# Three-layer graph network: relational, count-matrix and edge-message layers with checked fallback

A Trainium2 kernel in Tile, and a series of changes to it. Each change is traced through the code, then its result is given.

In `layer0` each of `d.NCH` chunks gathers up to 28 edge tiles into `G`; DVE builds one-hot tiles `S` and scales `G`, PE accumulates their products in `aps`, and DVE adds the sum into a 128-column window of `agg`. Between a chunk's products and that add, `count_group` handles five nodes at a time: SP loads 256 key rows into `kt`, DVE writes the one-hot tiles `hm` and `lm`, PE multiplies them into `cps`, and ScalarE copies the counts into the FP8 tile `C`. After 25 groups a block's `C` receives the identity, and `check()` sends it in parts to `Cd` while a ScalarE accumulator writes `cflag`. Tile supplies the semaphores and slot waits, and `manual_schedule` keeps DVE and SP in the written order. `flag` then reduces `cflag` into `bad`; `finish0`, `spread`, `layer2` and `finish2` follow, and `general()` runs only if `bad` is set.

## The inputs

The reference program's inputs, by name, type and shape:

~~~text
x: float32 [12500, 64]
src: int32 [412500]
dst: int32 [412500]
edge_attr_32: float32 [412500, 32]
edge_type_64: int32 [412500]
edge_weight1: float32 [412500, 1]
L0_gnn_basis: float32 [64, 64, 64]
L0_gnn_comp: float32 [64, 64]
L0_gnn_bias: float32 [64]
L0_gnn_res_w: float32 [64, 64]
L0_gnn_res_b: float32 [64]
L0_gnn_gamma: float32 [64]
L0_gnn_beta: float32 [64]
L1_gnn_W1: float32 [64, 128]
L1_gnn_b1: float32 [128]
L1_gnn_W2: float32 [128, 64]
L1_gnn_b2: float32 [64]
L2_gnn_mW1: float32 [160, 128]
L2_gnn_mb1: float32 [128]
L2_gnn_mW2: float32 [128, 64]
L2_gnn_mb2: float32 [64]
L2_gnn_uW1: float32 [128, 128]
L2_gnn_ub1: float32 [128]
L2_gnn_uW2: float32 [128, 64]
L2_gnn_ub2: float32 [64]
~~~

## The kernel

This version passes the check below. Parts that the changes do not touch are left out, as marked.

~~~python
from contextlib import ExitStack
import numpy as np
import concourse.bacc as bacc
import concourse.bass as bass
import concourse.tile as tile
from concourse import mybir
from concourse.bass_utils import run_bass_kernel_spmd
from concourse.masks import make_identity
F32 = mybir.dt.float32
F16 = mybir.dt.float16
BF16 = mybir.dt.bfloat16
I32 = mybir.dt.int32
F8 = mybir.dt.float8e4
AF = mybir.ActivationFunctionType
OP = mybir.AluOpType
AX = mybir.AxisListType
PSUM = bass.MemoryType.PSUM
DRAM = bass.MemoryType.DRAM
EPS = 1e-5
D = 64
R = 64
H = 128
DE = 32
BK = 125
CT = 28
UT = 14
RW = 643
GQ = 5
SB = 4
XS = 4096.0
BIG = 1 << 20
class Dims:
    def __init__(self, N, E):
        self.N, self.E = N, E
        self.NB = N // BK
        self.T = -(-E // 128)
        self.EP = self.T * 128
        self.NCH = -(-self.T // CT)
        self.TP = self.NCH * CT
        self.NR = -(-E // RW)
        self.KLR = max(self.EP, self.NR * RW) + 256
        self.GPB = BK // GQ
        self.NG = self.NB * self.GPB
        assert N % BK == 0 and self.NB % 4 == 0
    def tiles(self, c):
        return min(CT, self.T - c * CT)
FIRST = (
# ... lines 48 to 51 left out
WEIGHTS = (
# ... lines 53 to 71 left out
def pack(inp, spec):
    cols = []
    for _, w, rows in spec:
        c = np.zeros((128, w), np.float32)
        for r, v in rows(inp).items():
            c[r : r + v.shape[0]] = v
        cols.append(c)
    return np.concatenate(cols, axis=1)
def host_layout(inp, N, E):
    d = Dims(N, E)
    def pad(a, n, v):
        out = np.full((n,) + a.shape[1:], v, a.dtype)
        out[: a.shape[0]] = a
        return out
    def chunked(a, v):
        a = pad(a, d.EP, v)
        cols = []
        for c in range(d.NCH):
            n = d.tiles(c)
            s = c * CT * 128
            cols.append(a[s : s + n * 128].reshape(128, n))
        return pad(np.concatenate(cols, axis=1).T, d.TP, v).T
# ... lines 94 to 131 left out
    )
    return {k: np.ascontiguousarray(v) for k, v in a.items()}
class Gnn:
    def __init__(self, tc, N, E, ap, out, ctx, stop=None):
        self.tc, self.nc, self.d, self.ap, self.out = tc, tc.nc, Dims(N, E), ap, out
        self.ctx = ctx
        self.cp = ctx.enter_context(tc.tile_pool(name="cp", bufs=1))
        self.dr = ctx.enter_context(tc.tile_pool(name="dr", bufs=1, space=DRAM))
    def setup(self):
        nc, d, cp, dr, ap = self.nc, self.d, self.cp, self.dr, self.ap
        def const(name, shape, dt=F32):
            return cp.tile(shape, dt, name=name)
        self.ident = const("ident", [128, 128])
        make_identity(nc, self.ident)
        self.II = const("II", [128, D])
        nc.vector.tensor_add(self.II, self.ident[:, 0:D], self.ident[:, D:128])
        self.II2 = const("II2", [128, 2 * D])
        nc.vector.tensor_copy(self.II2[:, 0:D], self.II)
        nc.vector.tensor_copy(self.II2[:, D : 2 * D], self.II)
        self.iota = const("iota", [128, 128])
        nc.gpsimd.iota(
            self.iota, pattern=[[1, 128]], base=0, channel_multiplier=0,
            allow_small_or_imprecise_dtypes=True,
        )
        self.iota16 = const("iota16", [128, 512], F16)
        nc.gpsimd.iota(
            self.iota16, pattern=[[1, 512]], base=0, channel_multiplier=0,
            allow_small_or_imprecise_dtypes=True,
        )
        self.iotap = const("iotap", [128, 1])
        nc.gpsimd.iota(
            self.iotap, pattern=[[1, 1]], base=0, channel_multiplier=1,
            allow_small_or_imprecise_dtypes=True,
        )
        self.ones = const("ones", [128, 128])
        nc.vector.memset(self.ones, 1.0)
        self.ident8 = const("ident8", [128, 128], F8)
        nc.vector.tensor_copy(self.ident8, self.ident, saturate=False)
        self.m15 = const("m15", [128, 1])
        nc.vector.memset(self.m15, -15.0)
        def unpack(name, spec, eng):
            t = const(name, [128, sum(w for _, w, _ in spec)])
            eng.dma_start(t, ap[name])
            o = 0
            for n, w, _ in spec:
                setattr(self, n, t[:, o : o + w])
                o += w
        unpack("first", FIRST, nc.sync)
        unpack("weights", WEIGHTS, nc.scalar)
        self.compT, self.rw2 = self.compT[:D], self.rw2[:D]
        self.bias, self.mW2T, self.mb2, self.uW1b = (
            t[:D] for t in (self.bias, self.mW2T, self.mb2, self.uW1b)
        )
        self.Wc, self.uW1a = self.Wc[:DE], self.uW1a[: D + 1]
        self.Wm = const("Wm", [H, H])
        self.Wab = const("Wab", [D, 2 * H])
        nc.gpsimd.tensor_copy(self.Wab[:, 0:H], self.Wa[:D])
        nc.gpsimd.tensor_copy(self.Wab[:, H : 2 * H], self.Wb[:D])
        base_bi = const("base_bi", [128, d.NCH], I32)
        nc.scalar.dma_start(base_bi, ap["base"])
        self.base_bi, self.base_i = base_bi, base_bi[0:1, :]
        self.bp = const("bp", [128, d.NCH])
        nc.vector.tensor_scalar(self.bp, base_bi, self.iotap[:, 0:1], None, op0=OP.add)
        self.dl = const("dl", [128, d.TP])
        self.badcol = const("badcol", [128, 20])
        nc.vector.memset(self.badcol, 0.0)
        self.bad = const("bad", [1, 1], I32)
        self.deg = const("deg", [BK, d.NB])
        self.dinv = const("dinv", [BK, d.NB])
        self.din2 = const("din2", [BK, d.NB])
        self.dout2 = const("dout2", [BK, d.NB])
        self.cflag = const("cflag", [128, d.NB, GQ])
        self.rp5 = const("rp5", [1, d.NG], I32)
        self.zt = dr.tile([d.N * R, D], F32, name="zt")
        self.KL = dr.tile([d.KLR, 2], F32, name="KL")
        self.rpd = dr.tile([1, d.N + 128], F32, name="rpd")
        self.rp5d = dr.tile([1, d.NG], I32, name="rp5d")
        self.degd = dr.tile([1, d.N], F32, name="degd")
        self.Cd = [
            dr.tile([BK, SB, d.NB * BK], F8, name=f"Cd{b}") for b in range(d.NB // SB)
        ]
        self.dinvd = dr.tile([1, d.N], F32, name="dinvd")
        self.Pd = dr.tile([d.N, H], F32, name="Pd")
        self.Qd = dr.tile([d.N + 128, H], F32, name="Qd")
        self.x2Td = dr.tile([D, d.N], F32, name="x2Td")
        self.x2d = dr.tile([BK, d.NB * D], F32, name="x2d")
    def prep(self, pp, pool, rowp):
        nc, d, ap = self.nc, self.d, self.ap
        NB = d.NB
        rfi = pool.tile([BK, d.NR], I32, name="rfi")
        nc.scalar.dma_start(rfi, ap["rf"][0:1, :].to_broadcast([BK, d.NR]))
        rff = pool.tile([BK, d.NR], F32, name="rff")
        nc.vector.tensor_copy(rff, rfi)
        nval = pool.tile([BK, NB], F32, name="nval")
# ... lines 226 to 229 left out
        m = pool.tile([BK, NB], F32, name="m")
        scr = pool.tile([BK, max(RW, d.NR)], BF16, name="scr")
        for b in range(NB):
            nc.vector.tensor_scalar(
                scr[:, : d.NR], rff, nval[:, b : b + 1], None, op0=OP.is_lt, op1=OP.add,
                accum_out=m[:, b : b + 1],
            )
            if b % 4 == 3:
                yield
        ridx = pool.tile([BK, NB], I32, name="ridx")
        nc.vector.tensor_scalar(ridx, m, 1.0, 0.0, op0=OP.subtract, op1=OP.max)
        cnt = pool.tile([BK, NB], F32, name="cnt")
        for b in range(NB):
            rif = rowp.tile([BK, RW], F32, name="rif", bufs=3)
# ... lines 244 to 247 left out
            nc.vector.tensor_scalar(
                scr[:, :RW], rif, nval[:, b : b + 1], None, op0=OP.is_lt, op1=OP.add,
                accum_out=cnt[:, b : b + 1],
            )
            if b % 4 == 3:
                yield
        rp = pool.tile([BK, NB], F32, name="rp")
        nc.vector.scalar_tensor_tensor(rp, ridx, float(RW), cnt, op0=OP.mult, op1=OP.add)
        pt = pp.tile([128, 128], F32, name="pt")
        nc.tensor.matmul(pt[:NB, :BK], rp, self.ident[:BK, :BK], start=True, stop=True)
        rpT = pool.tile([NB, BK], F32, name="rpT")
        nc.vector.tensor_copy(rpT, pt[:NB, :BK])
        rpTi = pool.tile([NB, d.GPB], I32, name="rpTi")
        nc.vector.tensor_copy(rpTi, rpT[:, 0::GQ])
        nc.sync.dma_start(self.rp5d.rearrange("o (b g) -> (o b) g", g=d.GPB), rpTi)
        nc.sync.dma_start(self.rp5, self.rp5d)
        nc.sync.dma_start(self.rpd[:, 0 : d.N].rearrange("o (b p) -> (o b) p", p=BK), rpT)
        ce = pool.tile([1, 128], F32, name="ce")
        nc.vector.memset(ce, float(d.E))
        nc.sync.dma_start(self.rpd[:, d.N :], ce)
        rpn = pool.tile([NB, BK], F32, name="rpn")
        nc.sync.dma_start(rpn, self.rpd[:, 1 : d.N + 1].rearrange("o (b p) -> (o b) p", p=BK))
        gs = pool.tile([NB, d.GPB], F32, name="gs")
        nc.vector.tensor_sub(gs, rpn[:, GQ - 1 :: GQ], rpT[:, 0::GQ])
        degT = pool.tile([NB, BK], F32, name="degT")
        nc.vector.tensor_sub(degT, rpn, rpT)
# ... lines 274 to 276 left out
        nc.vector.tensor_scalar(gs, gs, 256.0, None, op0=OP.is_gt)
        nc.vector.tensor_reduce(self.badcol[:NB, 0:1], gs, axis=AX.X, op=OP.max)
        bn = pool.tile([1, d.NCH], I32, name="bn")
        nc.scalar.dma_start(bn, ap["basex"])
        bdf = pool.tile([1, d.NCH], F32, name="bdf")
        nc.vector.tensor_sub(bdf, bn, self.base_i)
        nc.vector.tensor_scalar(bdf, bdf, 127.0, None, op0=OP.is_gt)
        nc.vector.tensor_reduce(self.badcol[0:1, 1:2], bdf, axis=AX.X, op=OP.max)
    def flag(self, pp, pool):
        nc = self.nc
        nc.vector.tensor_reduce(self.badcol[:, 2:3], self.cflag.rearrange("p b i -> p (b i)"), axis=AX.X, op=OP.max)
        bc = pool.tile([128, 1], F32, name="bc")
        nc.vector.tensor_reduce(bc, self.badcol, axis=AX.X, op=OP.max)
        nc.vector.tensor_scalar(bc, bc, 1.0, None, op0=OP.min)
        pt = pp.tile([128, 128], F32, name="pt")
        nc.tensor.matmul(pt[:1, :1], bc, self.ones[:, 0:1], start=True, stop=True)
        nc.vector.tensor_scalar(self.bad, pt[:1, :1], 1.0, None, op0=OP.min)
    def beside_table(self, pp, pool, rowp):
# ... lines 295 to 298 left out
        for t0 in range(0, d.TP, q):
# ... lines 300 to 303 left out
            s = rowp.tile([128, q], I32, name="es")
            e = rowp.tile([128, q], I32, name="ee")
            t = rowp.tile([128, q], I32, name="ed")
# ... lines 307 to 320 left out
    def make_dinv(self, pool, pp, degT):
        nc, NB = self.nc, self.d.NB
        nc.sync.dma_start(self.degd.rearrange("o (b p) -> (o b) p", p=BK), degT)
        pt = pp.tile([128, 128], F32, name="pt")
        nc.tensor.matmul(pt[:BK, :NB], degT, self.ident[:NB, :NB], start=True, stop=True)
        nc.vector.tensor_copy(self.deg, pt[:BK, :NB])
        dgT = pool.tile([NB, BK], F32, name="dgT")
# ... lines 328 to 331 left out
        dg = pool.tile([BK, NB], F32, name="dg")
# ... lines 333 to 335 left out
        mx = pool.tile([BK, 2], F32, name="mx")
        nc.vector.tensor_reduce(mx[:, 0:1], dg, axis=AX.X, op=OP.max)
        nc.vector.tensor_reduce(mx[:, 1:2], self.dinv, axis=AX.X, op=OP.max)
        pt = pp.tile([128, 128], F32, name="pt")
        nc.tensor.matmul(pt[:2, :BK], mx, self.ident[:BK, :BK], start=True, stop=True)
        mr = pool.tile([2, 1], F32, name="mr")
        nc.vector.tensor_reduce(mr, pt[:2, :BK], axis=AX.X, op=OP.max)
        mb = pool.tile([2, 128], F32, name="mb")
        nc.vector.tensor_copy(mb, mr[:, 0:1].to_broadcast([2, 128]))
        sq = pool.tile([128, H], F32, name="sq")
        fr = pool.tile([128, 3], F32, name="fr")
# ... lines 347 to 352 left out
        pt = pp.tile([128, 128], F32, name="pt")
        nc.tensor.matmul(pt[:, 0:3], self.ones, fr, start=True, stop=True)
        nc.tensor.matmul(pt[:, 4:6], mb, self.ident[:2, :2], start=True, stop=True)
        b = pool.tile([128, 6], F32, name="bnd")
        nc.scalar.activation(b[:, 0:3], pt[:, 0:3], AF.Sqrt)
        nc.vector.tensor_copy(b[:, 4:6], pt[:, 4:6])
        t = pool.tile([128, 1], F32, name="bt")
# ... lines 360 to 365 left out
        r = pool.tile([128, 1], F32, name="br")
# ... lines 367 to 369 left out
    def keys(self, pool):
# ... lines 371 to 373 left out
        for i in range(-(-d.T // q)):
            a, b = i * q, min(d.T, (i + 1) * q)
            n = b - a
            s = pool.tile([128, q], I32, name="ks", bufs=1)
            nc.scalar.dma_start(s[:, :n], ap["src_n"][:, a:b])
            t = pool.tile([128, q], I32, name="kd", bufs=1)
            nc.scalar.dma_start(t[:, :n], ap["dst_n"][:, a:b])
            u = pool.tile([128, q], I32, name="kx", bufs=1)
            nc.scalar.dma_start(u[:, :n], ap["dstx_n"][:, a:b])
            hi = pool.tile([128, q], I32, name="khi", bufs=1)
# ... lines 384 to 386 left out
            kl = pool.tile([128, q, 2], F32, name="kkl", bufs=1)
# ... lines 388 to 394 left out
            f = pool.tile([128, q], F32, name="kf", bufs=1)
# ... lines 396 to 400 left out
        kp = pool.tile([128, pw, 2], F32, name="kp", bufs=1)
        nc.vector.memset(kp, float(1 << 22))
        full = npad // pw
        nc.scalar.dma_start(
            self.KL[d.EP : d.EP + full * pw, :].rearrange("(p t) v -> p t v", t=pw), kp[:full]
        )
        rest = npad - full * pw
        if rest:
            nc.scalar.dma_start(
                self.KL[d.EP + full * pw :, :].rearrange("(p t) v -> p t v", t=rest), kp[:1, :rest]
            )
    def rel_weights(self, pool, zp, pp):
        nc, d, ap = self.nc, self.d, self.ap
        M1 = self.M1 = pool.tile([2 * D, R, D], BF16, name="M1")
        M3 = self.M3 = pool.tile([2 * D, R, D], BF16, name="M3w")
        lo, up = slice(0, D), slice(D, 2 * D)
        for q in range(8):
            bas = zp.tile([R, 8, 2 * D], F32, name="bas")
            (nc.sync if q % 2 else nc.scalar).dma_start(
                bas.rearrange("b o i -> b (o i)"), self.ap["basis"][:, 1024 * q : 1024 * q + 1024]
            )
            ps = pp.tile([128, 1024], F32, name="zps2")
# ... lines 423 to 426 left out
            w1 = zp.tile([2 * D, 8, R], BF16, name="w1")
# ... lines 428 to 430 left out
            r = zp.tile([2 * D, 8, R], F32, name="wr")
            nc.vector.tensor_tensor(r, pv, w1, op=OP.subtract)
            w2 = zp.tile([2 * D, 8, R], BF16, name="w2")
# ... lines 434 to 436 left out
    def rel_table(self, zp, zb_, pp, beside):
# ... lines 438 to 441 left out
        for g in range(-(-d.N // 512)):
            n0, n1 = 512 * g, min(d.N, 512 * g + 512)
            w = n1 - n0
            xg = zp.tile([2 * D, 512], F32, name="xg")
# ... lines 446 to 448 left out
            x1 = zp.tile([2 * D, 512], BF16, name="zx1")
            nc.scalar.activation(x1[:, :w], xg[:, :w], AF.Copy)
            x3 = zp.tile([2 * D, 512], BF16, name="zx3")
            nc.gpsimd.tensor_copy(x3[lo, :w], x1[lo, :w])
            nc.vector.tensor_tensor(xg[:, :w], xg[:, :w], x1[:, :w], op=OP.subtract)
            x2 = zp.tile([2 * D, 512], BF16, name="zx2")
            nc.scalar.activation(x2[:, :w], xg[:, :w], AF.Copy)
            nc.vector.tensor_tensor(x3[up, :w], xg[up, :w], x2[up, :w], op=OP.subtract)
            for k in range(-(-w // 128)):
                a, b = 128 * k, min(w, 128 * k + 128)
                zb = zb_.tile([128, R * D], F32, name="zb")
                for q in range(4):
                    ps = pp.tile([128, 1024], F32, name="zps2")
# ... lines 462 to 469 left out
                    if q % 2:
                        nc.vector.tensor_copy(o, ps[: b - a, :])
                    else:
                        nc.scalar.activation(o, ps[: b - a, :], AF.Copy)
                nc.sync.dma_start(ztn[n0 + a : n0 + b, :], zb[: b - a, :])
# ... lines 475 to 477 left out
    def residual(self, pp, xg, n0, n1):
        nc = self.nc
        ps = pp.tile([128, 1024], F32, name="zps2")
        nc.tensor.matmul(ps[:, : n1 - n0], self.rw2, xg[:, : n1 - n0], start=True, stop=True)
        nc.scalar.activation(
            self.agg[D:128, n0:n1], ps[D:128, : n1 - n0], AF.Relu, bias=self.resb[D:128, :]
        )
    def layer0(self, jp, gp, sp, kp, cpool, pl, pc):
        nc, d, ap = self.nc, self.d, self.ap
        idx, w = self.idx0, self.w_t
        groups = list(range(d.NG))
        state = {}
        def check():
            if state.get("check"):
                Cf, b, i = state["check"].pop(0)
                n = d.NB * d.GPB
                nc.sync.dma_start(
                    self.Cd[b // SB][:, b % SB, i * n : (i + 1) * n], Cf[:BK, i * n : (i + 1) * n]
                )
                junk = jp.tile([128, n], F8, name="junk")
                nc.scalar.activation(
                    junk, Cf[:, i * n : (i + 1) * n], AF.Relu, bias=self.m15,
                    accum_out=self.cflag[:, b, i : i + 1], saturate=False,
                )
        def count_group(g):
            b, k = divmod(g, d.GPB)
            if k % 4 == 1:
                check()
            if k == 0:
                state["C"] = cpool.tile([128, d.NB, BK], F8, name="C")
            C = state["C"]
            off = nc.sync.value_load(self.rp5[0:1, g : g + 1], min_val=0, max_val=d.KLR - 256)
            t = kp.tile([128, 2, 2], F32, name="kt", bufs=24)
            nc.sync.dma_start(t, self.KL[bass.ds(off, 256), :].rearrange("(p j) v -> p j v", j=2))
            ps = pc.tile([128, GQ * d.NB], F32, name="cps")
            for j in range(2):
                hm = kp.tile([128, GQ * d.NB], BF16, name="hm")
                nc.vector.tensor_scalar(
                    hm, self.iota16[:, : GQ * d.NB], t[:, j, 0:1], float(-GQ * g * d.NB),
                    op0=OP.subtract, op1=OP.is_equal,
                )
                lm = kp.tile([128, 128], BF16, name="lm")
                nc.vector.tensor_scalar(
                    lm, self.iota16[:, :128], t[:, j, 1:2], None, op0=OP.is_equal
                )
                nc.tensor.matmul(ps, lm, hm, start=(j == 0), stop=(j == 1))
            nc.scalar.activation(
                C[:, :, GQ * k : GQ * k + GQ].rearrange("p h d -> p d h"),
                ps.rearrange("p (d h) -> p d h", h=d.NB), AF.Copy, saturate=False,
            )
            if k == d.GPB - 1:
                nc.vector.tensor_tensor(
                    C[:BK, b, :], C[:BK, b, :], self.ident8[:BK, :BK], op=OP.add, saturate=False
                )
                Cf = C.rearrange("p h d -> p (h d)")
                state["check"] = [(Cf, b, i) for i in range(GQ)]
        per = -(-d.NG // max(1, d.NCH - 2))
        for c in range(d.NCH):
            n, t0 = d.tiles(c), c * CT
            G = gp.tile([128, CT, D], F32, name="G")
# ... lines 538 to 542 left out
            ps = pl.tile([D, 128], F32, name="aps")
            for u0 in range(0, n, UT):
                m = min(UT, n - u0)
                sl = slice(t0 + u0, t0 + u0 + m)
                S = sp.tile([128, UT, 128], F32, name="S")
                nc.vector.tensor_tensor(
# ... lines 549 to 551 left out
                nc.vector.tensor_tensor(
                    G[:, u0 : u0 + m, :], G[:, u0 : u0 + m, :],
                    w[:, sl].unsqueeze(2).to_broadcast([128, m, D]), op=OP.mult,
                )
                for j in range(m):
                    nc.tensor.matmul(
                        ps, G[:, u0 + j, :], S[:, j, :],
                        start=(u0 + j == 0), stop=(u0 + j == n - 1),
                    )
            for g in groups[:per]:
                count_group(g)
            groups = groups[per:]
            off = nc.vector.value_load(self.base_i[0:1, c : c + 1], min_val=0, max_val=d.N - 1)
            a = self.agg[0:D, bass.ds(off, 128)]
            nc.vector.tensor_add(a, a, ps)
        for g in groups:
            count_group(g)
        while state["check"]:
            check()
    def norm(self, pool, y, out, n, tag=""):
        nc = self.nc
        s = pool.tile([BK, n], F32, name="lns" + tag)
        nc.vector.tensor_reduce(s, y, axis=AX.X, op=OP.add)
        nc.vector.tensor_scalar(s, s, 1.0 / D, None, op0=OP.mult)
        nc.vector.tensor_tensor(y, y, s.unsqueeze(2).to_broadcast([BK, n, D]), op=OP.subtract)
        q = pool.tile([BK, n, D], F32, name="lnq" + tag)
        nc.scalar.activation(q, y, AF.Square)
        v = pool.tile([BK, n], F32, name="lnv" + tag)
        nc.vector.tensor_reduce(v, q, axis=AX.X, op=OP.add)
        nc.vector.tensor_scalar(v, v, 1.0 / D, EPS, op0=OP.mult, op1=OP.add)
        nc.scalar.activation(v, v, AF.Sqrt)
        nc.vector.reciprocal(v, v)
        nc.vector.tensor_tensor(out, y, v.unsqueeze(2).to_broadcast([BK, n, D]), op=OP.mult)
    def split2(self, y, dst):
        nc = self.nc
        nc.scalar.activation(dst[:, :, 0:D], y, AF.Copy)
        nc.vector.tensor_tensor(dst[:, :, D : 2 * D], y, dst[:, :, 0:D], op=OP.subtract)
    def finish0(self, pool, wp, pp, pst, table=None):
        nc, d, ap = self.nc, self.d, self.ap
        NB, A, x1 = d.NB, self.agg, self.x1
        NS, W = NB // SB, SB * BK
        nc.scalar.dma_start(x1, ap["x_nb"].rearrange("p (b f) -> p b f", f=D))
        st = pool.tile([128, NS, 6], F32, name="st")
        for s in range(NS):
            sl = slice(s * W, s * W + W)
            nc.scalar.activation(A[0:D, sl], A[0:D, sl], AF.Relu, bias=self.bias)
            ps = pp.tile([128, 512], F32, name="yps")
            nc.tensor.matmul(ps[:, :W], self.II2, A[:, sl], start=True, stop=True)
            nc.vector.bn_stats(st[:, s, :], ps[:, :W])
        mv = pool.tile([128, 2], F32, name="mv0")
        nc.vector.bn_aggr(mv, st)
        rs = pool.tile([128, 1], F32, name="rs0")
# ... lines 604 to 607 left out
        sh = pool.tile([128, 1], F32, name="sh0")
        nc.vector.tensor_tensor(sh, mv[:, 0:1], rs, op=OP.mult)
        nc.vector.tensor_tensor(sh, self.beta, sh, op=OP.subtract)
        dg = pool.tile([128, D], F32, name="dg2")
        nc.vector.tensor_scalar(dg, self.II, rs[:, 0:1], None, op0=OP.mult)
        ps = pst.tile([1, D], F32, name="shp")
        nc.tensor.matmul(ps, sh[:D], self.ident[:D, :D], start=True, stop=True)
        sr = pool.tile([1, D], F32, name="shr")
        nc.vector.tensor_copy(sr, ps)
        dx = pool.tile([BK, NB], F32, name="dx")
        nc.vector.tensor_scalar(dx, self.dinv, XS if table is None else 1.0, None, op0=OP.mult)
        for p0 in range(0, NS, 5):
            p1 = min(NS, p0 + 5)
            n, sl = SB * (p1 - p0), slice(SB * p0, SB * p1)
            y = wp.tile([BK, 5 * SB, D], F32, name="y")
            for s in range(p0, p1):
                ps = pp.tile([128, 512], F32, name="yps")
                pv = ps[:BK, : SB * D].rearrange("p (k f) -> p k f", f=D)
                for k in range(SB):
                    b = SB * s + k
                    nc.tensor.matmul(
                        pv[:, k, :], A[:, BK * b : BK * b + BK], dg, start=True, stop=False
                    )
                    nc.tensor.matmul(pv[:, k, :], self.ones[0:1, :BK], sr, start=False, stop=True)
                nc.vector.tensor_tensor(
                    y[:, SB * (s - p0) : SB * (s - p0) + SB, :], pv,
# ... lines 634 to 640 left out
            if table is None:
                self.split2(y[:, :n, :], self.X2[:, sl, :])
            else:
                nc.sync.dma_start(table.rearrange("(b p) f -> p b f", p=BK)[:, sl, :], y[:, :n, :])
            nc.gpsimd.tensor_tensor(
                xx, xx, self.b2[:BK, None, :].to_broadcast([BK, n, D]), op=OP.add
            )
    def spread(self, src2, cin, pm, epilogue):
        nc, d = self.nc, self.d
        NB, HB, W = d.NB, d.NB // 4, SB * BK
        todo = []
        for s in range(NB // SB):
            ps = pm.tile([128, 512], F32, name="mps")
            marks = {(i + 1) * NB // (len(todo) + 1): f for i, f in enumerate(todo)}
            for half in range(4):
                C = cin.tile([BK, SB, HB, BK], F8, name="Cin")
# ... lines 657 to 671 left out
    def first_conv(self, s, ps, pool, pe):
        nc, W = self.nc, SB * BK
        dv = pool.tile([128, W], F32, name="dv")
        nc.scalar.dma_start(dv, self.dinvd[0:1, s * W : s * W + W].to_broadcast([128, W]))
        t = pool.tile([128, W], F32, name="t1")
        nc.vector.scalar_tensor_tensor(t, ps, 1.0 / XS, dv, op0=OP.mult, op1=OP.mult)
        return self.hidden(s, t, pool, pe)
    def hidden(self, s, t, pool, pe, table=None):
        nc, W = self.nc, SB * BK
        K, st = t.shape[0], {}
        def f1():
            ps = pe.tile([128, 512], F32, name="eps")
            nc.tensor.matmul(ps[:, :W], self.W1[:K], t, start=True, stop=True)
            h1 = pool.tile([H, W], F32, name="h1")
            nc.scalar.activation(h1, ps[:, :W], AF.Relu, bias=self.b1)
            st["h1"] = h1
        def f2():
            ps = pe.tile([128, 512], F32, name="eps")
# ... lines 690 to 696 left out
            m = pool.tile([BK, SB, D], F32, name="m")
# ... lines 698 to 705 left out
    def second_conv(self, s, ps, pool, pe):
        nc, W = self.nc, SB * BK
        t = pool.tile([128, W], F32, name="t1")
        nc.scalar.activation(t, ps, AF.Copy)
        y = pool.tile([BK, SB, D], F32, name="yc")
        def f0():
            ps = pe.tile([128, 512], F32, name="eps")
            pv = ps[:BK, : SB * D].rearrange("p (k f) -> p k f", f=D)
            for k in range(SB):
                nc.tensor.matmul(
                    pv[:, k, :], t[:, BK * k : BK * k + BK], self.II, start=True, stop=True
                )
            sl = slice(SB * s, SB * s + SB)
            nc.vector.tensor_tensor(
                y, pv, self.dout2[:, sl].unsqueeze(2).to_broadcast([BK, SB, D]), op=OP.mult
            )
        return [f0] + self.update1(s, y, pool, pe)
    def update1(self, s, y, pool, pe):
# ... lines 724 to 726 left out
        def f1():
            nc.vector.tensor_tensor(y, y, x, op=OP.add)
            self.norm(pool, y, x, SB)
        def f2():
            ps = pe.tile([128, 512], F32, name="eps")
# ... lines 732 to 736 left out
            xT = pool.tile([D, W], F32, name="xT")
# ... lines 738 to 746 left out
        def f3(i):
            ps = pe.tile([128, 512], F32, name="eps")
# ... lines 749 to 755 left out
            for table, o in ((self.Pd, 0), (self.Qd, H)):
                t = pool.tile([BK, 2, H], F32, name="pq")
# ... lines 758 to 768 left out
    def layer2(self, gp, ap_, sp, qp, pp, pa):
        nc, d, ap = self.nc, self.d, self.ap
        pend = []
        for c in range(d.NCH):
            n, t0 = d.tiles(c), c * CT
            offq = nc.sync.value_load(self.base_i[0:1, c : c + 1], min_val=0, max_val=d.N - 1)
            Q = qp.tile([128, H], F32, name="Q")
            nc.sync.dma_start(Q, self.Qd[bass.ds(offq, 128), :])
            pacc = pa.tile([H, 128], F32, name="pacc")
            for u0 in range(0, n, UT):
                m = min(UT, n - u0)
                sl = slice(t0 + u0, t0 + u0 + m)
                G = gp.tile([128, UT, H], F32, name="G2")
# ... lines 782 to 787 left out
                at = ap_.tile([DE, UT, 128], F32, name="at")
# ... lines 789 to 792 left out
                db = ap_.tile([128, UT * 128], I32, name="db")
# ... lines 794 to 797 left out
                ST = sp.tile([128, UT, 128], F32, name="ST")
# ... lines 799 to 802 left out
                S = sp.tile([128, UT, 128], F32, name="S2")
# ... lines 804 to 807 left out
                for j0 in range(0, m, 4):
                    k = min(4, m - j0)
                    ps = pp.tile([128, 4, H], F32, name="pre")
# ... lines 811 to 817 left out
                    nc.scalar.activation(g, g, AF.Relu)
                def scatter(G=G, S=S, m=m, u0=u0, n=n, pacc=pacc, c=c):
                    for j in range(m):
                        nc.tensor.matmul(
                            pacc, G[:, j, :], S[:, j, :],
                            start=(u0 + j == 0), stop=(u0 + j == n - 1),
                        )
                    if u0 + m == n:
                        off = nc.vector.value_load(
                            self.base_i[0:1, c : c + 1], min_val=0, max_val=d.N - 1
                        )
                        a = self.agg[:, bass.ds(off, 128)]
                        nc.vector.tensor_add(a, a, pacc)
# ... lines 831 to 835 left out
    def merge(self, pp):
        nc = self.nc
        ps = pp.tile([128, 512], F32, name="pB")
        nc.tensor.matmul(ps[:, :H], self.mW2T, self.uW1b, start=True, stop=True)
        nc.vector.tensor_copy(self.Wm, ps[:, :H])
        ps = pp.tile([128, 512], F32, name="pB")
        nc.tensor.matmul(ps[: D + 1, :H], self.mb2, self.uW1b, start=True, stop=True)
        nc.vector.tensor_copy(self.uW1a[D : D + 1, :], ps[D : D + 1, :H])
    def finish2(self, pool, p2, p3):
        nc, d, W = self.nc, self.d, SB * BK
        NS = d.NB // SB
        self.merge(p2)
        for p0 in range(0, NS, 2):
            p1 = min(NS, p0 + 2)
            n, sl = SB * (p1 - p0), slice(SB * p0, SB * p1)
            y = pool.tile([BK, 2 * SB, D], F32, name="y3")
            x2 = pool.tile([BK, 2 * SB, D], F32, name="x2f")
# ... lines 853 to 856 left out
            for s in range(p0, p1):
                xT = pool.tile([D + 1, W], F32, name="xT2")
                nc.sync.dma_start(xT[:D], self.x2Td[:, W * s : W * s + W])
                nc.sync.dma_start(xT[D : D + 1], self.degd[:, W * s : W * s + W])
                pB = p2.tile([H, 512], F32, name="pB")
# ... lines 862 to 865 left out
                u1 = pool.tile([H, W], F32, name="u1")
                nc.scalar.activation(u1, pB[:, :W], AF.Relu, bias=self.ub1)
                pC = p3.tile([BK, SB, D], F32, name="pC")
# ... lines 869 to 875 left out
            m = pool.tile([BK, n], F32, name="m3_")
# ... lines 877 to 879 left out
            sq = pool.tile([BK, 2 * SB, D], F32, name="sq3")[:, :n, :]
            nc.scalar.activation(sq, y, AF.Square)
            v = pool.tile([BK, n], F32, name="v3")
            nc.vector.tensor_reduce(v, sq, axis=AX.X, op=OP.add)
            r = pool.tile([BK, n], F32, name="r3")
# ... lines 885 to 890 left out
            q = pool.tile([BK, n], F32, name="q3")
# ... lines 892 to 897 left out
            o = pool.tile([BK, 2 * SB, D], F32, name="o3")[:, :n, :]
# ... lines 899 to 902 left out
    def slow_sum(self, width, messages, gp, sp, pq):
        nc, tc, d = self.nc, self.tc, self.d
        nk = self.agg.shape[1] // 128
        kb = gp.tile([128, nk], F32, name="kb")
# ... lines 907 to 911 left out
        with tc.For_i(0, d.NCH, 1) as c:
            dc = gp.tile([128, CT], I32, name="dc")
            nc.sync.dma_start(dc, self.ap["dst_t"][:, bass.ds(c * CT, CT)])
            di = gp.tile([128, CT, 128], F32, name="di")
# ... lines 916 to 919 left out
            M = messages(c, dc, gp)
            with tc.For_i(0, nk, 1) as k:
                S = sp.tile([128, CT, 128], F32, name="Ss")
                nc.vector.tensor_scalar(S, di, kb[:, bass.ds(k, 1)], None, op0=OP.is_equal)
                ps = pq.tile([128, 128], F32, name="sps")
# ... lines 925 to 931 left out
    def gathered(self, table, idx, G, width):
        for j in range(CT):
            self.nc.gpsimd.indirect_dma_start(
                out=G[:, j, 0:width], out_offset=None, in_=table,
                in_offset=bass.IndirectOffsetOnAxis(ap=idx[:, j : j + 1], axis=0),
            )
    def general(self):
        nc, tc, d, ap = self.nc, self.tc, self.d, self.ap
        NB, tp = d.NB, tc.tile_pool
        Xd = self.dr.tile([d.N, D], F32, name="Xd")
        Md = self.dr.tile([d.N, D], F32, name="Md")
        self.general_parts(Xd, Md)
    def general_parts(self, Xd, Md):
        nc, tc, d, ap = self.nc, self.tc, self.d, self.ap
        NB, tp = d.NB, tc.tile_pool
        def chunk(name, c, gp, dt=I32):
            t = gp.tile([128, CT], dt, name="s_" + name)
            nc.sync.dma_start(t, ap[name][:, bass.ds(c * CT, CT)])
            return t
        def messages0(c, dc, gp):
            s, e, w = chunk("src_t", c, gp), chunk("et_t", c, gp), chunk("w_t", c, gp, F32)
            nc.vector.scalar_tensor_tensor(s, s, float(R), e, op0=OP.mult, op1=OP.add)
            G = gp.tile([128, CT, D + 1], F32, name="sG")
            nc.vector.memset(G[:, :, D : D + 1], 1.0)
            self.gathered(self.zt, s, G, D)
            nc.vector.tensor_tensor(
                G[:, :, 0:D], G[:, :, 0:D], w.unsqueeze(2).to_broadcast([128, CT, D]), op=OP.mult
            )
            return G
        def messages1(table):
            def f(c, dc, gp):
                s = chunk("src_t", c, gp)
                G = gp.tile([128, CT, D], F32, name="sG")
                self.gathered(table, s, G, D)
                return G
            return f
        def messages2(c, dc, gp):
            s = chunk("src_t", c, gp)
            dx = gp.tile([128, CT], I32, name="dx")
            nc.vector.tensor_scalar(dx, dc, float(d.N - 1), None, op0=OP.min)
            at = gp.tile([DE, CT, 128], F32, name="sat")
# ... lines 973 to 976 left out
            G = gp.tile([128, CT, H], F32, name="sG2")
            Gq = gp.tile([128, CT, H], F32, name="sGq")
# ... lines 979 to 981 left out
            for j0 in range(0, CT, 4):
                ps = self.pre_ps.tile([128, 4, H], F32, name="spre")
# ... lines 984 to 989 left out
        def summed(width, messages):
            with ExitStack() as c1:
                gp = c1.enter_context(tp(name="sg", bufs=1))
                sp = c1.enter_context(tp(name="ss", bufs=2))
                pq = c1.enter_context(tp(name="sq", bufs=2, space=PSUM))
                self.pre_ps = c1.enter_context(tp(name="sq2", bufs=2, space=PSUM))
                self.slow_sum(width, messages, gp, sp, pq)
        nk = -(-d.N // 128)
        with ExitStack() as c0:
            aggp = c0.enter_context(tp(name="saggp", bufs=1))
            self.agg = aggp.tile([128, nk * 128], F32, name="sagg")
            self.x1 = aggp.tile([BK, NB, D], F32, name="sx1")
            summed(D + 1, messages0)
            nc.sync.dma_start(self.degd, self.agg[D : D + 1, 0 : d.N])
            with ExitStack() as c1:
# ... lines 1005 to 1007 left out
                degT = pool.tile([NB, BK], F32, name="sdegT")
                nc.sync.dma_start(degT, self.degd.rearrange("o (b p) -> (o b) p", p=BK))
                self.make_dinv(pool, pp, degT)
                for n0 in range(0, d.N, 512):
                    n1 = min(d.N, n0 + 512)
                    xg = zp.tile([D, 512], F32, name="sxg")
                    nc.sync.dma_start(xg[:, : n1 - n0], ap["xT"][:, n0:n1])
                    self.residual(pp, xg, n0, n1)
            with ExitStack() as c1:
                pool = c1.enter_context(tp(name="sf0", bufs=1))
                wp = c1.enter_context(tp(name="sf0w", bufs=1))
                pp = c1.enter_context(tp(name="sf0p", bufs=4, space=PSUM))
                pst = c1.enter_context(tp(name="sf0s", bufs=1, space=PSUM))
                self.finish0(pool, wp, pp, pst, table=Xd)
            for table, stages in ((Xd, 1), (Md, 2)):
                summed(D, messages1(table))
                with ExitStack() as c1:
                    ep = c1.enter_context(tp(name="sep", bufs=2))
                    pe = c1.enter_context(tp(name="spe", bufs=2, space=PSUM))
                    W = SB * BK
                    for s in range(NB // SB):
                        own = ep.tile([BK, SB, D], F32, name="own")
# ... lines 1030 to 1032 left out
                        ps = pe.tile([128, 512], F32, name="eps")
# ... lines 1034 to 1040 left out
                        y = ep.tile([BK, SB, D], F32, name="yc")
# ... lines 1042 to 1047 left out
                        if stages == 2:
                            todo = self.update1(s, y, ep, pe)
                        else:
                            ps = pe.tile([128, 512], F32, name="eps")
# ... lines 1052 to 1056 left out
                            t = ep.tile([D, W], F32, name="t1")
                            nc.vector.tensor_copy(t, ps[:D, :W])
                            todo = self.hidden(s, t, ep, pe, table=Md)
                        for f in todo:
                            f()
            summed(H, messages2)
            with ExitStack() as c1:
                pool = c1.enter_context(tp(name="sf2", bufs=2))
                p2 = c1.enter_context(tp(name="sf2b", bufs=2, space=PSUM))
                p3 = c1.enter_context(tp(name="sf2c", bufs=2, space=PSUM))
                self.finish2(pool, p2, p3)
    def run(self):
        nc, tc, d, ap = self.nc, self.tc, self.d, self.ap
        NB = d.NB
        tp = tc.tile_pool
        self.setup()
        with ExitStack() as c0:
            aggp = c0.enter_context(tp(name="aggp", bufs=1))
            self.agg = aggp.tile([128, d.N + 128], F32, name="agg0")
# ... lines 1076 to 1078 left out
            self.idx0 = edgep.tile([128, d.TP], I32, name="idx0")
            self.w_t = edgep.tile([128, d.TP], F32, name="w_t")
            with ExitStack() as c1:
                p1 = c1.enter_context(tp(name="pz", bufs=1))
                pz = c1.enter_context(tp(name="psz", bufs=3, space=PSUM))
                pr = c1.enter_context(tp(name="psr", bufs=2, space=PSUM))
                with tp(name="wz", bufs=2) as wz:
                    self.rel_weights(p1, wz, pz)
                zp = c1.enter_context(tp(name="zp", bufs=2))
# ... lines 1088 to 1090 left out
            with ExitStack() as c1:
                jp = c1.enter_context(tp(name="l0", bufs=1))
                gp = c1.enter_context(tp(name="l0g", bufs=3))
                sp = c1.enter_context(tp(name="l0s", bufs=2))
                kp = c1.enter_context(tp(name="l0k", bufs=6))
                cpool = c1.enter_context(tp(name="l0c", bufs=2))
                pl = c1.enter_context(tp(name="l0p", bufs=2, space=PSUM))
                pc = c1.enter_context(tp(name="l0q", bufs=4, space=PSUM))
                with tc.manual_schedule(engines={mybir.EngineType.DVE, mybir.EngineType.SP}):
                    self.layer0(jp, gp, sp, kp, cpool, pl, pc)
            edges.close()
            with tp(name="fl", bufs=1) as fl, tp(name="flp", bufs=1, space=PSUM) as flp:
                self.flag(flp, fl)
            l1 = ExitStack()
            l1p = l1.enter_context(tp(name="l1", bufs=1, side="right"))
            self.x1 = l1p.tile([BK, NB, D], F32, name="x1")
            self.X2 = l1p.tile([BK, NB, 2 * D], F16, name="X2")
            with ExitStack() as c1:
                pool = c1.enter_context(tp(name="f0", bufs=1))
                wp = c1.enter_context(tp(name="f0w", bufs=2))
                pp = c1.enter_context(tp(name="f0p", bufs=4, space=PSUM))
                pst = c1.enter_context(tp(name="f0s", bufs=1, space=PSUM))
                self.finish0(pool, wp, pp, pst)
        with ExitStack() as c1:
            m2p = c1.enter_context(tp(name="m2p", bufs=1))
            self.M2 = m2p.tile([BK, NB, 2 * D], F16, name="M2")
            cin = c1.enter_context(tp(name="cin", bufs=5))
            ep = c1.enter_context(tp(name="ep", bufs=2))
            pm = c1.enter_context(tp(name="pm", bufs=3, space=PSUM))
            pe = c1.enter_context(tp(name="pe1", bufs=4, space=PSUM))
            self.spread(self.X2, cin, pm, lambda s, ps: self.first_conv(s, ps, ep, pe))
            zq = m2p.tile([128, H], F32, name="zq")
# ... lines 1123 to 1126 left out
        with ExitStack() as c0:
            aggp = c0.enter_context(tp(name="aggp2", bufs=1))
            self.agg = aggp.tile([128, d.N + 128], F32, name="agg2")
            nc.vector.memset(self.agg, 0.0)
            self.srci = aggp.tile([128, d.TP], I32, name="srci")
            nc.sync.dma_start(self.srci, ap["src_t"])
            with ExitStack() as c1:
                gp = c1.enter_context(tp(name="l2g", bufs=4))
                ap_ = c1.enter_context(tp(name="l2a", bufs=2))
                sp = c1.enter_context(tp(name="l2s", bufs=2))
                qp = c1.enter_context(tp(name="l2q", bufs=3))
                pp = c1.enter_context(tp(name="l2p", bufs=4, space=PSUM))
                pa = c1.enter_context(tp(name="l2b", bufs=2, space=PSUM))
                with tc.manual_schedule(engines={mybir.EngineType.DVE, mybir.EngineType.SP}):
                    self.layer2(gp, ap_, sp, qp, pp, pa)
            with ExitStack() as c1:
                pool = c1.enter_context(tp(name="f2", bufs=2))
                p2 = c1.enter_context(tp(name="f2b", bufs=2, space=PSUM))
                p3 = c1.enter_context(tp(name="f2c", bufs=2, space=PSUM))
                self.finish2(pool, p2, p3)
        bad = nc.values_load(self.bad[0:1, 0:1], min_val=0, max_val=1)
        with tc.If(bad > 0):
            self.general()
def gnn(tc, N, E, ap, out):
    with ExitStack() as ctx:
        Gnn(tc, N, E, ap, out, ctx).run()
def kernel(**inputs):
    inp = {k: np.asarray(v) for k, v in inputs.items()}
    N, E = inp["x"].shape[0], inp["src"].shape[0]
    arrays = host_layout(inp, N, E)
    nc = bacc.Bacc("TRN2", target_bir_lowering=False, num_devices=1)
    aps = {
        k: nc.dram_tensor("in_" + k, a.shape, mybir.dt.from_np(a.dtype), kind="ExternalInput").ap()
        for k, a in arrays.items()
    }
    out = nc.dram_tensor("out", (BK, N // BK * D), F32, kind="ExternalOutput").ap()
    with tile.TileContext(nc) as tc:
        gnn(tc, N, E, aps, out)
    r = run_bass_kernel_spmd(nc, [{"in_" + k: a for k, a in arrays.items()}], core_ids=[0])
    o = r.results[0]["out"]
    return np.ascontiguousarray(o.reshape(BK, N // BK, D).transpose(1, 0, 2)).reshape(N, D)
~~~

## The check

Each version is built for the chip and then run in the instruction-level simulator with its race detector on. The run must end, and the outputs must be finite and agree with the reference within bounds. A version can fail by a data race (a PSUM bank conflict among them), a semaphore race, a deadlock, NaN or inf, wrong values, a read of memory that it has not written, or a refusal by the build. The simulator fills memory that was never written with NaN and refuses most reads of bytes that still belong to an earlier tile. Tile gives a tile its slot at its first write; tiles of one tag take their slots in the order in which the code first writes them, while other ready work may be reordered; a deadlock over slots is found when the kernel is built.

## Change 1, to the kernel above

~~~diff
--- before.py
+++ after.py
@@ -200,7 +200,7 @@
         self.dinv = const("dinv", [BK, d.NB])
         self.din2 = const("din2", [BK, d.NB])
         self.dout2 = const("dout2", [BK, d.NB])
-        self.cflag = const("cflag", [128, d.NB, GQ])
+        self.cflag = const("cflag", [128, d.NB, 10])
         self.rp5 = const("rp5", [1, d.NG], I32)
         self.zt = dr.tile([d.N * R, D], F32, name="zt")
         self.KL = dr.tile([d.KLR, 2], F32, name="KL")
~~~

The change gives the constant tile `cflag` ten columns per block in place of `GQ`, and leaves the code that fills and reads it as it was. Two things are to be checked: whether every element of `cflag` that the `tensor_reduce` in `flag` reads has been written by `check()` before it, and whether the wider `cflag` still fits in SBUF beside the other pools.

`check()` writes `cflag` through `accum_out=self.cflag[:, b, i : i + 1]`. Its `i` comes from `state["check"] = [(Cf, b, i) for i in range(GQ)]`, and `GQ = 5`, so each block fills columns 0 to 4. The tile now has ten columns per block, and the line that creates it writes nothing into it.

`flag` reduces `self.cflag.rearrange("p b i -> p (b i)")`, which is all 10 × `d.NB` elements of a partition. When the last `check()` has run, 5 × `d.NB` of them hold a result. Columns 5 to 9 of every block are read without a write before them. On a chip, stale bytes there would enter `bad`, which decides whether `general()` runs.

The size is no obstacle. `self.iota16[:, : GQ * d.NB]` has 512 columns to draw on, so `d.NB`, a multiple of 4, is at most 100, and five more F32 columns cost at most 2000 bytes per partition. What breaks is the `tensor_reduce` in `flag`, which takes in memory that was never written.

Verdict: it reads memory that it has not written, or goes out of bounds.

Result: the version read memory that it had not written, or went out of bounds.

~~~text
RuntimeError: Attempt to read data for sbuf tensor cflag_102 (id: 28) accessed memory that's partially uninitialized
~~~

## Change 2, to the kernel above

~~~diff
--- before.py
+++ after.py
@@ -200,7 +200,7 @@
         self.dinv = const("dinv", [BK, d.NB])
         self.din2 = const("din2", [BK, d.NB])
         self.dout2 = const("dout2", [BK, d.NB])
-        self.cflag = const("cflag", [128, d.NB, GQ])
+        self.cflag = const("cflag", [128, d.NB, 10])
         self.rp5 = const("rp5", [1, d.NG], I32)
         self.zt = dr.tile([d.N * R, D], F32, name="zt")
         self.KL = dr.tile([d.KLR, 2], F32, name="KL")
@@ -487,21 +487,29 @@
         idx, w = self.idx0, self.w_t
         groups = list(range(d.NG))
         state = {}
+        NP = 10
+        n8 = -(-d.NB * BK // NP)
+        def diagonal():
+            C, b = state["done"]
+            nc.vector.tensor_tensor(
+                C[:BK, b, :], C[:BK, b, :], self.ident8[:BK, :BK], op=OP.add, saturate=False
+            )
+            Cf = C.rearrange("p h d -> p (h d)")
+            state["check"] = [(Cf, b, i) for i in range(NP)]
         def check():
-            if state.get("check"):
-                Cf, b, i = state["check"].pop(0)
-                n = d.NB * d.GPB
-                nc.sync.dma_start(
-                    self.Cd[b // SB][:, b % SB, i * n : (i + 1) * n], Cf[:BK, i * n : (i + 1) * n]
-                )
-                junk = jp.tile([128, n], F8, name="junk")
-                nc.scalar.activation(
-                    junk, Cf[:, i * n : (i + 1) * n], AF.Relu, bias=self.m15,
-                    accum_out=self.cflag[:, b, i : i + 1], saturate=False,
-                )
+            Cf, b, i = state["check"].pop(0)
+            a, e = i * n8, min(d.NB * BK, (i + 1) * n8)
+            nc.sync.dma_start(self.Cd[b // SB][:, b % SB, a:e], Cf[:BK, a:e])
+            junk = jp.tile([128, n8], F8, name="junk")
+            nc.scalar.activation(
+                junk[:, : e - a], Cf[:, a:e], AF.Relu, bias=self.m15,
+                accum_out=self.cflag[:, b, i : i + 1], saturate=False,
+            )
         def count_group(g):
             b, k = divmod(g, d.GPB)
-            if k % 4 == 1:
+            if b and k == 2:
+                diagonal()
+            if b and k > 2 and k % 2 and state["check"]:
                 check()
             if k == 0:
                 state["C"] = cpool.tile([128, d.NB, BK], F8, name="C")
@@ -516,7 +524,7 @@
                     hm, self.iota16[:, : GQ * d.NB], t[:, j, 0:1], float(-GQ * g * d.NB),
                     op0=OP.subtract, op1=OP.is_equal,
                 )
-                lm = kp.tile([128, 128], BF16, name="lm")
+                lm = kp.tile([128, 128], BF16, name="lm", bufs=10)
                 nc.vector.tensor_scalar(
                     lm, self.iota16[:, :128], t[:, j, 1:2], None, op0=OP.is_equal
                 )
@@ -526,12 +534,8 @@
                 ps.rearrange("p (d h) -> p d h", h=d.NB), AF.Copy, saturate=False,
             )
             if k == d.GPB - 1:
-                nc.vector.tensor_tensor(
-                    C[:BK, b, :], C[:BK, b, :], self.ident8[:BK, :BK], op=OP.add, saturate=False
-                )
-                Cf = C.rearrange("p h d -> p (h d)")
-                state["check"] = [(Cf, b, i) for i in range(GQ)]
-        per = -(-d.NG // max(1, d.NCH - 2))
+                state["done"] = (C, b)
+        per = -(-d.NG // max(1, d.NCH - 1))
         for c in range(d.NCH):
             n, t0 = d.tiles(c), c * CT
             G = gp.tile([128, CT, D], F32, name="G")
@@ -541,7 +545,7 @@
                     in_offset=bass.IndirectOffsetOnAxis(ap=idx[:, t0 + j : t0 + j + 1], axis=0),
                 )
             ps = pl.tile([D, 128], F32, name="aps")
-            for u0 in range(0, n, UT):
+            def weigh(u0):
                 m = min(UT, n - u0)
                 sl = slice(t0 + u0, t0 + u0 + m)
                 S = sp.tile([128, UT, 128], F32, name="S")
@@ -553,19 +557,25 @@
                     G[:, u0 : u0 + m, :], G[:, u0 : u0 + m, :],
                     w[:, sl].unsqueeze(2).to_broadcast([128, m, D]), op=OP.mult,
                 )
-                for j in range(m):
-                    nc.tensor.matmul(
-                        ps, G[:, u0 + j, :], S[:, j, :],
-                        start=(u0 + j == 0), stop=(u0 + j == n - 1),
-                    )
-            for g in groups[:per]:
-                count_group(g)
-            groups = groups[per:]
+                return [(u0 + j, S[:, j, :]) for j in range(m)]
+            def products(todo):
+                for j, S in todo:
+                    nc.tensor.matmul(ps, G[:, j, :], S, start=(j == 0), stop=(j == n - 1))
+            todo = weigh(0)
+            for i in range(per):
+                if i == per // 3 and n > UT:
+                    todo += weigh(UT)
+                if groups:
+                    count_group(groups.pop(0))
+                k = min(len(todo), 2) if i < per - 1 else len(todo)
+                products(todo[:k])
+                todo = todo[k:]
             off = nc.vector.value_load(self.base_i[0:1, c : c + 1], min_val=0, max_val=d.N - 1)
             a = self.agg[0:D, bass.ds(off, 128)]
             nc.vector.tensor_add(a, a, ps)
         for g in groups:
             count_group(g)
+        diagonal()
         while state["check"]:
             check()
     def norm(self, pool, y, out, n, tag=""):
@@ -1095,8 +1105,8 @@
                 kp = c1.enter_context(tp(name="l0k", bufs=6))
                 cpool = c1.enter_context(tp(name="l0c", bufs=2))
                 pl = c1.enter_context(tp(name="l0p", bufs=2, space=PSUM))
-                pc = c1.enter_context(tp(name="l0q", bufs=4, space=PSUM))
-                with tc.manual_schedule(engines={mybir.EngineType.DVE, mybir.EngineType.SP}):
+                pc = c1.enter_context(tp(name="l0q", bufs=6, space=PSUM))
+                with tc.manual_schedule():
                     self.layer0(jp, gp, sp, kp, cpool, pl, pc)
             edges.close()
             with tp(name="fl", bufs=1) as fl, tp(name="flp", bufs=1, space=PSUM) as flp:
~~~

The change defers each block's diagonal add and ten-part `check()` into the next block, interleaves counting with the edge matmuls, resizes pools, and fixes every engine's order. Two things are to be checked: whether ten `check()` calls cover each finished `C` in `Cd` and `cflag` before its slot is reused, and whether the written order lets every wait on `S`, `hm`, `lm` and `cps` slots be met.

`d.NB` is a multiple of 4, so `n8` is exactly 12.5 × `d.NB`, and ten parts `a:e` cover the 125 × `d.NB` elements of `Cf`. `state["done"]` is set at k = 24; `diagonal()` takes that pair at k = 2 of the next block, and `check()` runs at k = 3, 5, … 21, ten pops. The closing `diagonal()` and loop serve the last block, so every column of `cflag` is written. `cpool` has two slots: a `C` returns to a slot two blocks on, at k = 0, after those ten reads.

All engines keep the written order, so a wait is met when its releaser is written earlier. The matmul that reads an `hm` and an `lm` stands in the same trip; their slots return six and ten tiles on. A `cps` slot is freed by the activation six groups back. A chunk makes at most two `S` tiles, and its last trip issues all of `todo` before the next `weigh(0)`. Two `aps` and six `cps` slots, each at most 2 KiB, take PSUM's eight banks one apiece, so by the Trainium skill's PSUM page one `start` clears no bits of the other's open group.

Verdict: it passes the check.

Result: the version passed the check.

## Change 3, on top of change 2

~~~diff
--- before.py
+++ after.py
@@ -519,7 +519,7 @@
             nc.sync.dma_start(t, self.KL[bass.ds(off, 256), :].rearrange("(p j) v -> p j v", j=2))
             ps = pc.tile([128, GQ * d.NB], F32, name="cps")
             for j in range(2):
-                hm = kp.tile([128, GQ * d.NB], BF16, name="hm")
+                hm = kp.tile([128, GQ * d.NB], BF16, name="hm", bufs=10)
                 nc.vector.tensor_scalar(
                     hm, self.iota16[:, : GQ * d.NB], t[:, j, 0:1], float(-GQ * g * d.NB),
                     op0=OP.subtract, op1=OP.is_equal,
@@ -533,8 +533,7 @@
                 C[:, :, GQ * k : GQ * k + GQ].rearrange("p h d -> p d h"),
                 ps.rearrange("p (d h) -> p d h", h=d.NB), AF.Copy, saturate=False,
             )
-            if k == d.GPB - 1:
-                state["done"] = (C, b)
+            state["done"] = (C, b)
         per = -(-d.NG // max(1, d.NCH - 1))
         for c in range(d.NCH):
             n, t0 = d.tiles(c), c * CT
~~~

The change gives `hm` ten slots and sets `state["done"]` after every group rather than only after a block's last one. Two things are to be checked: whether `state["done"]` names the completed block's `C` and `b` each time `diagonal()` reads it, and whether every byte of `C` that `check()` sends to `Cd` and reduces into `cflag` has been written by then.

`state["done"] = (C, b)` now runs at the end of every `count_group`. In block 1, the groups k = 0 and k = 1 therefore store block 1's own `C`, replacing the pair that block 0 left at k = 24. At k = 2, `if b and k == 2:` calls `diagonal()` before that group's own work, so it takes the unfinished `C` with b = 1.

A group writes `C[:, :, GQ * k : GQ * k + GQ]`, five columns. After two groups, columns 0 to 9 of 125 are written. `diagonal()` reads `C[:BK, b, :]`, all 125 columns, on DVE. Block 1's `C` is the second tile of `cpool`, and whatever its slot held before belongs to an earlier tile. Columns 10 to 124 are not yet this tile's data, and the simulator refuses the read.

A second fault lies behind it: block 0's pair never reaches `diagonal()`, so its columns of `cflag` stay unwritten. `flag` reads them only after `layer0`, so the `C` read is met first. A chip would send partial counts to `Cd`.

Verdict: it reads memory that it has not written, or goes out of bounds.

Result: the version read memory that it had not written, or went out of bounds.

~~~text
RuntimeError: Attempt to read data for sbuf tensor C_6042 (id: 706) accessed memory that's potentially conflicting with
  - zb_5096 (line 459, 
~~~

## Change 4, on top of change 2

~~~diff
--- before.py
+++ after.py
@@ -519,7 +519,7 @@
             nc.sync.dma_start(t, self.KL[bass.ds(off, 256), :].rearrange("(p j) v -> p j v", j=2))
             ps = pc.tile([128, GQ * d.NB], F32, name="cps")
             for j in range(2):
-                hm = kp.tile([128, GQ * d.NB], BF16, name="hm")
+                hm = kp.tile([128, GQ * d.NB], BF16, name="hm", bufs=10)
                 nc.vector.tensor_scalar(
                     hm, self.iota16[:, : GQ * d.NB], t[:, j, 0:1], float(-GQ * g * d.NB),
                     op0=OP.subtract, op1=OP.is_equal,
~~~

The change gives the tag `hm` ten slots instead of the pool's six, the count that `lm` already has. Two things are to be checked: whether the larger `l0k` pool still fits in SBUF beside the tiles live during `layer0`, and whether each `hm` slot's next write waits for the matmul that reads its earlier tile, under the fixed order of all engines.

An `hm` tile is `GQ * d.NB` BF16 values. `self.iota16[:, : GQ * d.NB]` has 512 columns and `d.NB` is a multiple of 4, so `d.NB` is at most 100 and a tile at most 1000 bytes per partition; four more slots cost 4000. At that size `agg` takes 50,512 bytes, three `G` 21,504, two `S` 14,336, two `C` 25,000, `hm` 10,000, and `lm`, `kt` and `junk` under 5000. That is about 126,000 of the roughly 208 KiB that the Trainium skill's SBUF page gives as usable, leaving over 80,000 for `idx0`, `w_t` and the constants, which keep their sizes, so the added 4000 could overflow only if these already filled nearly all of it.

Each group writes two `hm` tiles, so a slot returns after five groups. The write into it waits for the matmul of group g − 5, written earlier on PE. That matmul needs its own `hm` and `lm`, written earlier on DVE, and a `cps` slot freed by the activation of group g − 11. Edge products ahead of it on PE use `S` and `G` from an earlier `weigh`. Every wait points backwards in the written order, so no circle forms and no tile is overwritten unread.

Verdict: it passes the check.

Result: the version passed the check.
